# A change to a kernel

A Trainium2 kernel in raw Bass. Each change is traced through the code before it is run; then its result is given, and at the end why.

## The inputs

From the reference program:

~~~python
kernel_name = 'mk_adaln_ffn_d1_seqx_r4_5d9366'
~~~

The reference program's inputs, by name, type and shape:

~~~text
x: float32 [8, 256, 256]
cond_256: float32 [8, 64]
L0_cond_q_right: float32 [4, 64]
L0_cond_spectral_gate: float32 [1, 1, 1, 64]
L0_ffn_router_w: float32 [256, 8]
L0_ffn_router_b: float32 [8]
L0_ffn_w1: float32 [8, 256, 2048]
L0_ffn_b1: float32 [8, 2048]
L0_ffn_w2: float32 [8, 1024, 256]
L0_ffn_b2: float32 [8, 256]
~~~

## The kernel

This version passes the check below. Parts that the changes do not touch are left out, as marked.

~~~python
import concourse.bass as bass
from concourse import mybir
from contextlib import ExitStack
def adaln_moe_ffn_kernel(nc, x, cond, q_right, gate, router_w, router_b, w1, b1, w2, b2, out):
    F32 = mybir.dt.float32
    F32R = mybir.dt.float32r
    BF16 = mybir.dt.bfloat16
    I32 = mybir.dt.int32
    U32 = mybir.dt.uint32
    ALU = mybir.AluOpType
    ACT = mybir.ActivationFunctionType
    AX = mybir.AxisListType
    P = 128
    BATCH, SEQ, DIM = x.shape
    TOK = BATCH * SEQ
    NB = TOK // P
    NE = router_w.shape[1]
    HID = w2.shape[1]
    QC = 4
    QD = DIM // QC
    KH = DIM // P
    JH = QD // KH
    NC = HID // P
    ITEM = 256
    NSUB = ITEM // P
    STEP = 64
    NSTEP = ITEM // STEP
    MAX_ITEMS = TOK // ITEM + NE - 1
    TAB = MAX_ITEMS + 3
    UNIT = 1024
    W1U = KH * 2 * HID // UNIT
    W2U = HID // P * DIM // UNIT
    WU = W1U + W2U
    CPU2 = UNIT // DIM
    RING = 4
    BIG = 4096
# ... lines 37 to 40 left out
    with ctx:
        def sb(name, cols, dt=F32, rows=P):
            return ctx.enter_context(nc.sbuf_tensor(name, [rows, cols], dt))
        def ps(name):
            return ctx.enter_context(nc.psum_tensor(name, [P, 512], F32))
        def sem(name):
            return ctx.enter_context(nc.semaphore(name))
# ... lines 48 to 50 left out
        arena = sb("arena", NB * DIM)
        x_tok = arena[:, :].rearrange("p (n d) -> p n d", n=NB)
# ... lines 53 to 64 stand in the diff
        b1_rows = sb("b1_rows", P)
        b1_t = sb("b1_t", P)
        b1_cur = sb("b1_cur", 2 * NC)
        b2_all = sb("b2_all", NE * DIM)
        g_cur = sb("g_cur", NSUB, I32)
# ... lines 70 to 76 stand in the diff
        ones16 = sb("ones16", P, BF16)
        ones = sb("ones", P)
# ... lines 79 to 83 left out
        mask_j = sb("mask_j", JH)
        mask_c = sb("mask_c", QC)
        q_rows = sb("q_rows", QD, rows=13)
# ... lines 87 to 89 left out
        nrm = sb("nrm", 4 * KH * 2)
        mats = sb("mats", 2 * KH * 16)
# ... lines 92 to 99 stand in the diff
        lg = sb("lg", NB * NE)
        eq = sb("eq", NB * NE)
        mx = sb("mx", NB)
# ... lines 103 to 107 left out
        slot = sb("slot", NB, I32)
        slot_q = sb("slot_q", NB, I32)
        slot_r = sb("slot_r", NB, I32)
        idx_f = sb("idx_f", 3 * TAB * NSUB)
        def part(a, at, cols):
            return a[:, at:at + cols]
# ... lines 114 to 121 stand in the diff
        xr_ps = ps("xr_ps")
        rt_ps = ps("rt_ps")
        consts_ready = sem("consts_ready")
        pool_chain = sem("pool_chain")
        dve_chain = sem("dve_chain")
        q_loaded = sem("q_loaded")
        small_loaded = sem("small_loaded")
        b2_loaded = sem("b2_loaded")
        x_loaded = [sem(f"x_loaded{g}") for g in range(4)]
        w_loaded = [sem(f"w_loaded{u}") for u in range(WU)]
        q_repeated = sem("q_repeated")
        q_spread = sem("q_spread")
# ... lines 134 to 147 stand in the diff
        slots_ready = sem("slots_ready")
        idx_summed = sem("idx_summed")
        ctrl_ready = sem("ctrl_ready")
        idx_ready = sem("idx_ready")
        w1_hi_done = sem("w1_hi_done")
        w2_hi_done = sem("w2_hi_done")
        w1_split = sem("w1_split")
        w2_split = sem("w2_split")
        gathered = sem("gathered")
        scattered = sem("scattered")
        xb_done = sem("xb_done")
        xg_turned = sem("xg_turned")
# ... lines 160 to 163 left out
        b1_cur_done = sem("b1_cur_done")
# ... lines 165 to 169 left out
        mm2_done = sem("mm2_done")
        y_done = sem("y_done")
        block = ctx.enter_context(nc.Block())
        def w_col(parity, unit):
            return parity * (WU * UNIT) + unit * UNIT
        def f_steps(w):
            return w & 3
        def f_two(w):
            return (w >> 1) & 1
        def f_prep(w):
            return (w >> 2) & 1
        def f_first(w):
            return (w >> 3) & 1
        def f_expert(w):
            return (w >> 4).with_bounds(min_val=0, max_val=NE - 1)
# ... lines 185 to 196 stand in the diff
            w1_v = w1.rearrange("e (m k) (ag f) -> e m (k ag) f", k=KH, ag=2)
            w2_v = w2.rearrange("e (h c p) d -> e h p c d", h=W2U, p=P)
            def load_unit(e, u):
                if u < W1U:
                    dst = w_raw[:, u * UNIT:(u + 1) * UNIT].rearrange("p (b f) -> p b f", b=2 * KH)
                    sp.dma_start(dst, w1_v[e, :, :, u * 256:(u + 1) * 256]).then_inc(w_loaded[u], 16)
                else:
                    dst = w_raw[:, u * UNIT:(u + 1) * UNIT].rearrange("p (c d) -> p c d", d=DIM)
# ... lines 205 to 210 stand in the diff
                        sp.wait_ge(w1_split, e * W1U - (W1U - u - 1))
                    else:
                        sp.wait_ge(w2_split, e * W2U - (W2U - (u - W1U) - 1))
                    load_unit(e, u)
        @block.gpsimd
        def _(pool):
            count = [0]
            def link(ins):
                count[0] += 1
                ins.then_inc(pool_chain, 1)
                pool.wait_ge(pool_chain, count[0])
            nc.gpsimd.memset(ones[:, :], 1.0).then_inc(pool_chain, 1)
# ... lines 223 to 228 left out
            nc.gpsimd.affine_select(out=ident[:, :], in_=ones[:, :], compare_op=ALU.is_equal, fill=0.0,
                                    base=0, pattern=[[-1, P]], channel_multiplier=1).then_inc(consts_ready, 1)
            left = ((1, -1, -1, -1), (1, 1, -1, 1), (1, 1, 1, -1), (1, -1, 1, 1))
            right = ((1, -1, -1, -1), (1, 1, 1, -1), (1, -1, 1, 1), (1, 1, -1, 1))
            for a in range(QC):
                for b in range(QC):
# ... lines 235 to 237 left out
                    last = nc.gpsimd.memset(sgn_r[:, a * 16 + b * 4 + m:a * 16 + b * 4 + m + 1],
                                            float(right[a][b] * conj))
# ... lines 240 to 245 stand in the diff
                                    base=-1, pattern=[[1, P]], channel_multiplier=-1).then_inc(consts_ready, 1)
            def lo_unit(parity, u, done, hi_done, n_hi):
                pool.wait_ge(hi_done, n_hi)
                nc.gpsimd.tensor_tensor(w_lo[:, bass.ds(w_col(parity, u), UNIT)],
                                        w_raw[:, u * UNIT:(u + 1) * UNIT],
                                        w_hi[:, bass.ds(w_col(parity, u), UNIT)].bitcast(F32),
                                        ALU.subtract).then_inc(done, 1)
            for u in range(W1U):
                lo_unit(0, u, w1_split, w1_hi_done, u + 1)
            pool.wait_ge(idx_ready, 1)
            pool.wait_ge(ctrl_ready, 1)
            last_item = load_last(pool)
            row_bound = pool.to_reg(TOK - 1)
            def issue_gather(idx):
                for s in range(NSUB):
                    nc.gpsimd.indirect_dma_start(
                        out=xg[:, s * DIM:(s + 1) * DIM], out_offset=None, in_=x_flat,
                        in_offset=bass.IndirectOffsetOnAxis(ap=idx[:, s:s + 1], axis=0),
# ... lines 264 to 270 stand in the diff
                    b2_all[:, bass.ds(e * DIM, DIM)].unsqueeze(1).to_broadcast([P, NSUB, DIM]),
                    ALU.add).then_inc(xb_done, 1)
            issue_gather(g_idx[:, 0:NSUB])
            pool.wait_ge(b2_loaded, 16)
            pool.wait_ge(gathered, 16 * NSUB)
            add_b2(0, load_word(pool, 0))
            pool.wait_ge(xb_done, 1)
            pool.wait_ge(xg_turned, 1)
            issue_gather(g_idx[:, NSUB:2 * NSUB])
# ... lines 280 to 289 stand in the diff
                    nc.gpsimd.indirect_dma_start(
# ... lines 291 to 336 stand in the diff
                                     ACT.Copy).then_inc(w1_hi_done if u < W1U else w2_hi_done, 1)
            for u in range(WU):
# ... lines 339 to 345 stand in the diff
            last_item = load_last(act)
            def gates(i, c, n):
                act.wait_ge(mm1_done, i * NC + (c + 1))
                nc.scalar.activation(sig[:, c % RING, 0:n], pair[c % RING][:, ITEM:ITEM + n], ACT.Sigmoid,
                                     bias=b1_cur[:, NC + c:NC + c + 1]).then_inc(sig_done, 1)
            def hi_u(i, g, n):
# ... lines 352 to 382 stand in the diff
                        with act.If(f_two(word) > 0):
                            item(i, word, ITEM, True)
# ... lines 385 to 392 left out
        def _(dve):
            count = [0]
            def link(ins):
                count[0] += 1
                ins.then_inc(dve_chain, 1)
                dve.wait_ge(dve_chain, count[0])
            V = nc.vector
            dve.wait_ge(q_loaded, 48)
            for k in range(KH):
# ... lines 402 to 408 stand in the diff
            V.tensor_scalar(m4i[:, :], iota[:, 0:TAB], -float(NSTEP), None, ALU.mult)
            dve.wait_ge(q_spread, 1)
# ... lines 411 to 417 left out
            V.tensor_scalar(nrm[:, 0:4], nrm[:, 0:4], EPS, None, ALU.add).then_inc(sums_ready, 1)
# ... lines 419 to 429 left out
            for k in range(KH):
                V.tensor_tensor(
                    prod[:, k * 64:(k + 1) * 64].rearrange("p (c d b) -> p c d b", c=QC, d=QC),
                    ml[:, k].rearrange("p (c b) -> p c b", c=QC).unsqueeze(2).to_broadcast([P, QC, QC, QC]),
                    mr[:, k].rearrange("p (b d) -> p d b", b=QC).unsqueeze(1).to_broadcast([P, QC, QC, QC]),
                    ALU.mult).then_inc(dve_chain, 1)
# ... lines 436 to 445 stand in the diff
            link(V.tensor_tensor(nrm[:, 8:12], nrm[:, 8:12], nrm[:, 4:8], ALU.add))
            link(V.tensor_scalar(nrm[:, 8:12], nrm[:, 8:12], 0.5, None, ALU.mult))
            link(V.reciprocal(nrm[:, 12:16], nrm[:, 8:12]))
# ... lines 449 to 470 stand in the diff
            rev3 = rev[:, :].unsqueeze(1).to_broadcast([P, NB, NE])
# ... lines 472 to 478 stand in the diff
            link(V.tensor_tensor(eq3, eq3, rev3, ALU.mult))
            link(V.tensor_reduce(mx[:, :], eq3, AX.X, ALU.max))
            V.tensor_tensor(oh[:, :].rearrange("p (e n) -> p n e", n=NB), rev3,
                            mx[:, :].unsqueeze(2).to_broadcast([P, NB, NE]), ALU.is_equal).then_inc(oh_ready, 1)
# ... lines 483 to 500 left out
            link(V.tensor_tensor(gex3, gex3, off.unsqueeze(2).to_broadcast([P, NE, NB]), ALU.add))
            link(V.tensor_tensor(pos[:, :], prefix, gex[:, :], ALU.add))
# ... lines 503 to 513 stand in the diff
                                 slot_q[:, :].unsqueeze(2).to_broadcast([P, NB, TS]), ALU.is_equal))
# ... lines 515 to 520 stand in the diff
                                     for a in range(4))
            i_bc = iota[:, 0:TAB].unsqueeze(2).to_broadcast([P, TAB, NE])
            rem, steps, first, prep, expert, word, tmp3 = (cv[:, a * TAB:(a + 1) * TAB] for a in range(7))
# ... lines 524 to 537 left out
            V.tensor_reduce(steps, tmp_s, AX.X, ALU.add)
# ... lines 539 to 562 stand in the diff
            copy_xt(0)
            split_x(0)
            def gated(i, c, n):
                dve.wait_ge(sig_done, i * NC + (c + 1))
                V.scalar_tensor_tensor(u32[:, c, 0:n], pair[c % RING][:, 0:n], b1_cur[:, c:c + 1],
                                       sig[:, c % RING, 0:n], ALU.add, ALU.mult).then_inc(pair_free, 1)
            def lo_u(i, g, n):
                dve.wait_ge(u_hi_done, i * (NC // 2) + (g + 1))
                uv = [u[:, 2 * g * ITEM:(2 * g + 2) * ITEM].rearrange("p (c t) -> p c t", c=2)[:, :, 0:n]
                      for u in (u_lo, u_hi)]
                V.tensor_tensor(uv[0], u32[:, 2 * g:2 * g + 2, 0:n], uv[1].bitcast(F32), ALU.subtract)\
                    .then_inc(u_lo_done, 1)
            def lo_unit(parity, u, n_hi):
                dve.wait_ge(w1_hi_done, n_hi)
# ... lines 577 to 623 stand in the diff
                        with dve.Else():
                            item(i, word, P, True)
                    with dve.Else():
                        with dve.If(f_two(word) > 0):
# ... lines 628 to 685 stand in the diff
            last.then_inc(idx_summed, 1)
            def turn_item(i):
                pe.wait_ge(gathered, i * (16 * NSUB) + 16 * NSUB)
                if not (isinstance(i, int) and i == 0):
                    pe.wait_ge(xg_t_done, i)
                for k in range(KH):
                    for s in range(NSUB):
                        xk = xg[:, s * DIM:(s + 1) * DIM].rearrange("p (m k) -> p k m", k=KH)
                        last = T.transpose(xt_ps[:, k * ITEM + s * P:k * ITEM + (s + 1) * P], xk[:, k], ident[:, :])
                last.then_inc(xg_turned, 1)
            def rotate(i):
                pe.wait_ge(xg_t_done, i + 1)
                if not (isinstance(i, int) and i == 0):
                    pe.wait_ge(xr_lo_done, i)
                for k in range(KH):
                    last = T.matmul(xr_ps[:, k * ITEM:(k + 1) * ITEM], rot[:, k * P:(k + 1) * P],
                                    xg_t[:, k * ITEM:(k + 1) * ITEM], start=True, stop=True)
                last.then_inc(rotated, 1)
            pe.wait_ge(idx_ready, 1)
            turn_item(0)
# ... lines 706 to 717 stand in the diff
                    for ag in range(2):
# ... lines 719 to 787 stand in the diff
def kernel(**inputs):
# ... lines 789 to 805 left out
~~~

## The check

Each version is built for the chip and then run in the instruction-level simulator with its race detector on. The run must end, and the outputs must be finite and agree with the reference within bounds. A version can fail by a data race, a semaphore race, a deadlock, NaN or inf, wrong values, a read of memory that it has not written, or a refusal by the build. The simulator fills memory that was never written with NaN and refuses most reads of bytes that still belong to an earlier tile. The race detector takes semaphore waits and drains, with what follows from them, as order. Queue order serves between TensorE's matmuls and transposes, except in the row-tile case below; on another engine it does not order a compute instruction's write after an earlier compute instruction's read, whatever the distance. It also counts as data races, when nothing orders them, two engines on one PSUM bank and 32-partition quadrant, reads included; two matmuls from different row tiles of one tiling mode into one bank and quadrant; and two Pool instructions in which different Q7 cores both read or both write the same 16 partitions, the cores being counted from each operand's start partition. A wait on an engine's compute instruction covers its earlier compute instructions. Most reads of SBUF or PSUM bytes last written under another tensor's name are refused, padding included.

## Change 1, to the kernel above

~~~diff
--- before.py
+++ after.py
@@ -53,12 +53,12 @@
         u32 = arena[:, 0:NC * ITEM].rearrange("p (c t) -> p c t", c=NC)
         sig = arena[:, NC * ITEM:NC * ITEM + RING * ITEM].rearrange("p (c t) -> p c t", c=RING)
         arena_t = sb("arena_t", NB * DIM)
-        x_t = arena_t[:, :].rearrange("p (n k t) -> p n k t", n=NB, k=KH)
-        xb = arena_t[:, 0:4 * NSUB * DIM]
+        x_t = arena_t[:, :].rearrange("p (k t) -> p k t", k=KH)
+        xb = arena_t[:, 0:2 * NSUB * DIM]
         u_hi = sb("u_hi", NC * ITEM, F32R)
         u_lo = sb("u_lo", NC * ITEM, F32R)
-        xr_hi = sb("xr_hi", 2 * KH * ITEM, F32R)
-        xr_lo = sb("xr_lo", 2 * KH * ITEM, F32R)
+        xr_hi = sb("xr_hi", KH * ITEM, F32R)
+        xr_lo = sb("xr_lo", KH * ITEM, F32R)
         xg = sb("xg", NSUB * DIM)
         xg_t = sb("xg_t", KH * ITEM)
         y_out = sb("y_out", NSUB * DIM)
@@ -70,7 +70,7 @@
         s_cur = sb("s_cur", NSUB, I32)
         g_idx = sb("g_idx", TAB * NSUB, I32)
         s_idx = sb("s_idx", TAB * NSUB, I32)
-        ctrl = sb("ctrl", 2 + TAB, I32)
+        ctrl = sb("ctrl", 1 + TAB, I32)
         ident = sb("ident", P)
         iota = sb("iota", P)
         lower = sb("lower", P, BF16)
@@ -92,8 +92,11 @@
         prod = sb("prod", KH * 64)
         r_full = sb("r_full", KH * 16)
         coef = sb("coef", KH * QC)
+        coef_t = sb("coef_t", KH * QC)
         rot = sb("rot", KH * P)
         rot_t = sb("rot_t", KH * P)
+        logits_t = sb("logits_t", TOK, rows=NE)
+        iota16 = sb("iota16", P, BF16)
         wr = sb("wr", KH * NE)
         wr_rot = sb("wr_rot", KH * NE)
         rb = sb("rb", NE)
@@ -114,8 +117,8 @@
         ct = part(arena, NC * ITEM + RING * ITEM, 4 * TAB * NE)
         cv = part(arena, NC * ITEM + RING * ITEM + 4 * TAB * NE, 8 * TAB)
         q_oh = part(arena, NC * ITEM + RING * ITEM + 4 * TAB * NE + 8 * TAB, NB * TAB * NSUB // 2).bitcast(BF16)
-        slot_oh = part(arena_t, 4 * NSUB * DIM, NB * P // 2).bitcast(BF16).rearrange("p (n r) -> p n r", n=NB)
-        q_val = part(arena_t, 4 * NSUB * DIM + NB * P // 2, NB * TAB * NSUB).bitcast(BF16)
+        slot_oh = part(arena_t, 2 * NSUB * DIM, NB * P // 2).bitcast(BF16).rearrange("p (n r) -> p n r", n=NB)
+        q_val = part(arena_t, 2 * NSUB * DIM + NB * P // 2, NB * TAB * NSUB).bitcast(BF16)
         pair = [ps(f"pair{b}") for b in range(RING)]
         y_ps = ps("y_ps")
         xt_ps = ps("xt_ps")
@@ -134,14 +137,15 @@
         sums_ready = sem("sums_ready")
         roots_ready = sem("roots_ready")
         rot_ready = sem("rot_ready")
-        rot_turned = sem("rot_turned")
         rot_t_ready = sem("rot_t_ready")
         wr_turned = sem("wr_turned")
         wr_ready = sem("wr_ready")
         b1_turned = sem("b1_turned")
+        b1_t_done = sem("b1_t_done")
         x_turned = sem("x_turned")
-        x_t_even = sem("x_t_even")
-        x_t_odd = sem("x_t_odd")
+        x_t_done = sem("x_t_done")
+        logits_t_ready = sem("logits_t_ready")
+        logits_t_done = sem("logits_t_done")
         logits_ready = sem("logits_ready")
         oh_ready = sem("oh_ready")
         ranks_ready = sem("ranks_ready")
@@ -185,12 +189,10 @@
         def load_last(eng):
             return eng.value_load(ctrl[0:1, 0:1], min_val=NE - 1, max_val=MAX_ITEMS - 1)
         def load_word(eng, i):
-            return eng.value_load(ctrl[0:1, bass.ds(i + 2, 1)], min_val=0, max_val=127)
+            return eng.value_load(ctrl[0:1, bass.ds(i + 1, 1)], min_val=0, max_val=127)
         @block.sync
         def _(sp):
             sp.dma_start(q_rows[0:8, :], cond).then_inc(q_loaded, 16)
-            sp.dma_start(q_rows[8:12, :], q_right).then_inc(q_loaded, 16)
-            sp.dma_start(q_rows[12:13, :], gate.rearrange("a b c j -> (a b c) j")).then_inc(q_loaded, 16)
             xv = x_flat.rearrange("(p n) d -> p n d", p=P)
             for g in range(4):
                 sp.dma_start(x_tok[:, 4 * g:4 * g + 4, :], xv[:, 4 * g:4 * g + 4, :]).then_inc(x_loaded[g], 16)
@@ -205,6 +207,7 @@
                     sp.dma_start(dst, w2_v[e, u - W1U]).then_inc(w_loaded[u], 16)
             for u in range(WU):
                 load_unit(0, u)
+            sp.dma_start(b2_all[:, :], b2.rearrange("e d -> (e d)").partition_broadcast(P)).then_inc(b2_loaded, 16)
             with sp.Fori(1, NE) as e:
                 for u in range(WU):
                     if u < W1U:
@@ -240,6 +243,8 @@
             last.then_inc(consts_ready, 1)
             nc.gpsimd.iota(iota[:, :], pattern=[[1, P]], base=0, channel_multiplier=0,
                            allow_small_or_imprecise_dtypes=True).then_inc(consts_ready, 1)
+            nc.gpsimd.iota(iota16[:, :], pattern=[[1, P]], base=0, channel_multiplier=0,
+                           allow_small_or_imprecise_dtypes=True).then_inc(consts_ready, 1)
             nc.gpsimd.iota(pcol[:, :], pattern=[[0, 1]], base=1, channel_multiplier=1,
                            allow_small_or_imprecise_dtypes=True).then_inc(consts_ready, 1)
             nc.gpsimd.affine_select(out=lower[:, :], in_=ones16[:, :], compare_op=ALU.is_ge, fill=0.0,
@@ -264,7 +269,7 @@
                         bounds_check=row_bound, oob_is_err=False).then_inc(gathered, 16)
             def add_b2(i, word):
                 e = f_expert(word)
-                dst = xb[:, bass.ds((i & 3) * (NSUB * DIM), NSUB * DIM)]
+                dst = xb[:, bass.ds((i & 1) * (NSUB * DIM), NSUB * DIM)]
                 nc.gpsimd.tensor_tensor(
                     dst.rearrange("p (s d) -> p s d", s=NSUB),
                     xg[:, :].rearrange("p (s d) -> p s d", s=NSUB),
@@ -280,10 +285,27 @@
             for u in range(W2U):
                 lo_unit(0, W1U + u, w2_split, w2_hi_done, u + 1)
             base = count[0]
-            def scatter(i, step):
+            def item(i, first=False):
+                word = load_word(pool, i)
+                if not first:
+                    pool.wait_ge(scattered, i * (16 * NSUB))
+                pool.wait_ge(gathered, i * (16 * NSUB) + 32 * NSUB)
+                add_b2(i + 1, load_word(pool, i + 1))
+                pool.wait_ge(xb_done, i + 2)
+                pool.wait_ge(xg_turned, i + 2)
+                nc.gpsimd.tensor_copy(g_cur[:, :], g_idx[:, bass.ds(i * NSUB + 2 * NSUB, NSUB)])\
+                    .then_inc(pool_chain, 1)
+                step = pool.to_reg(i * 2 + (base + 1))
+                pool.wait_ge(idx_ready, 1)
+                pool.wait_ge(pool_chain, step)
+                issue_gather(g_cur)
+                with pool.If(f_prep(word) > 0):
+                    e = f_expert(word)
+                    for u in range(W2U):
+                        lo_unit((e + 1) & 1, W1U + u, w2_split, w2_hi_done, e * W2U + W2U + u + 1)
                 pool.wait_ge(y_done, i + 1)
                 nc.gpsimd.tensor_copy(s_cur[:, :], s_idx[:, bass.ds(i * NSUB, NSUB)]).then_inc(pool_chain, 1)
-                step = pool.to_reg(step)
+                step = pool.to_reg(i * 2 + (base + 2))
                 pool.wait_ge(idx_ready, 1)
                 pool.wait_ge(pool_chain, step)
                 for s in range(NSUB):
@@ -291,46 +313,32 @@
                         out=out_flat, out_offset=bass.IndirectOffsetOnAxis(ap=s_cur[:, s:s + 1], axis=0),
                         in_=y_out[:, s * DIM:(s + 1) * DIM], in_offset=None,
                         bounds_check=row_bound, oob_is_err=False).then_inc(scattered, 16)
-            def item(i):
-                word = load_word(pool, i)
-                if not isinstance(i, int):
-                    pool.wait_ge(scattered, i * (16 * NSUB) - 16 * NSUB)
-                pool.wait_ge(gathered, i * (16 * NSUB) + 32 * NSUB)
-                add_b2(i + 1, load_word(pool, i + 1))
-                pool.wait_ge(xb_done, i + 2)
-                pool.wait_ge(xg_turned, i + 2)
-                nc.gpsimd.tensor_copy(g_cur[:, :], g_idx[:, bass.ds(i * NSUB + 2 * NSUB, NSUB)])\
-                    .then_inc(pool_chain, 1)
-                step = base + 1 if isinstance(i, int) and i == 0 else pool.to_reg(i * 2 + base)
-                pool.wait_ge(idx_ready, 1)
-                pool.wait_ge(pool_chain, step)
-                issue_gather(g_cur)
-                if not (isinstance(i, int) and i == 0):
-                    scatter(i - 1, i * 2 + (base + 1))
-                with pool.If(f_prep(word) > 0):
-                    e = f_expert(word)
-                    for u in range(W2U):
-                        lo_unit((e + 1) & 1, W1U + u, w2_split, w2_hi_done, e * W2U + W2U + u + 1)
-            item(0)
-            item(1)
-            with pool.Fori(2, MAX_ITEMS) as i:
+            item(0, first=True)
+            with pool.Fori(1, MAX_ITEMS) as i:
                 with pool.If(i <= last_item):
                     item(i)
-            scatter(last_item, last_item * 2 + (base + 2))
             pool.wait_ge(scattered, last_item * (16 * NSUB) + 16 * NSUB)
             pool.wait_ge(gathered, last_item * (16 * NSUB) + 48 * NSUB)
         @block.scalar
         def _(act):
+            act.dma_start(q_rows[8:12, :], q_right).then_inc(q_loaded, 16)
+            act.dma_start(q_rows[12:13, :], gate.rearrange("a b c j -> (a b c) j")).then_inc(q_loaded, 16)
             act.dma_start(wr[:, :], router_w.rearrange("(m k) e -> m (k e)", k=KH)).then_inc(small_loaded, 16)
             act.dma_start(rb[:, :], router_b.partition_broadcast(P)).then_inc(small_loaded, 16)
             act.dma_start(b1_rows[:, :], b1.rearrange("e (c f) -> (e c) f", f=P)).then_inc(small_loaded, 16)
-            act.dma_start(b2_all[:, :], b2.rearrange("e d -> (e d)").partition_broadcast(P)).then_inc(b2_loaded, 16)
-            act.wait_ge(sums_ready, 1)
-            nc.scalar.activation(nrm[:, 4:8], nrm[:, 0:4], ACT.Sqrt).then_inc(roots_ready, 1)
-            for f in range(1, NB // 2, 2):
+            for f in range(NB // 2):
+                if f == 2:
+                    act.wait_ge(sums_ready, 1)
+                    nc.scalar.activation(nrm[:, 4:8], nrm[:, 0:4], ACT.Sqrt).then_inc(roots_ready, 1)
                 act.wait_ge(x_turned, f + 1)
-                nc.scalar.activation(arena_t[:, f * 512:(f + 1) * 512], pair[f % RING][:, :], ACT.Copy)\
-                    .then_inc(x_t_odd, 1)
+                nc.scalar.activation(x_t[:, f % 2, (f // 2) * 512:(f // 2 + 1) * 512], pair[f % RING][:, :], ACT.Copy)\
+                    .then_inc(x_t_done, 1)
+            act.wait_ge(b1_turned, 1)
+            nc.scalar.activation(b1_t[:, :], y_ps[:, 0:P], ACT.Copy).then_inc(b1_t_done, 1)
+            for g in range(4):
+                act.wait_ge(logits_t_ready, g + 1)
+                nc.scalar.activation(logits_t[:, g * 512:(g + 1) * 512], (xt_ps, xr_ps)[g % 2][0:NE, :], ACT.Copy)\
+                    .then_inc(logits_t_done, 1)
             def hi_unit(parity, u, n_loaded):
                 act.wait_ge(w_loaded[u], n_loaded)
                 nc.scalar.activation(w_hi[:, bass.ds(w_col(parity, u), UNIT)], w_raw[:, u * UNIT:(u + 1) * UNIT],
@@ -339,7 +347,7 @@
                 hi_unit(0, u, 16)
             def split_x(i):
                 act.wait_ge(rotated, i + 1)
-                nc.scalar.activation(xr_hi[:, bass.ds((i & 1) * (KH * ITEM), KH * ITEM)], xr_ps[:, :], ACT.Copy)\
+                nc.scalar.activation(xr_hi[:, :], xr_ps[:, :], ACT.Copy)\
                     .then_inc(xr_hi_done, 1)
             split_x(0)
             act.wait_ge(ctrl_ready, 1)
@@ -352,31 +360,18 @@
                 act.wait_ge(pair_free, i * NC + (RING + 2 * g + 2))
                 nc.scalar.activation(u_hi[:, 2 * g * ITEM:(2 * g + 2) * ITEM].rearrange("p (c t) -> p c t", c=2)[:, :, 0:n],
                                      u32[:, 2 * g:2 * g + 2, 0:n], ACT.Copy).then_inc(u_hi_done, 1)
-            def item(i, word, n, prep, first=False):
-                e = 0 if first else f_expert(word)
+            def item(i, word, n, prep):
+                e = f_expert(word)
                 act.wait_ge(b1_cur_done, e + 1)
-                for c in range(RING):
+                for c in range(NC):
                     gates(i, c, n)
-                    if prep and c < W1U:
+                    if prep and c < WU:
                         hi_unit((e + 1) & 1, c, e * 16 + 32)
-                split_x(i + 1)
-                if not first:
-                    act.wait_ge(mm2_done, i)
-                hi_u(i, 0, n)
-                hi_u(i, 1, n)
-                for c in range(RING, NC):
-                    gates(i, c, n)
-                    if prep and c - RING < W2U:
-                        hi_unit((e + 1) & 1, W1U + c - RING, e * 16 + 32)
-                    if c % 2 == 1 and c > RING + 1:
+                    if c % 2 == 0 and c > 0:
                         hi_u(i, c // 2 - 1, n)
                 hi_u(i, NC // 2 - 1, n)
-            word = load_word(act, 0)
-            with act.If(f_two(word) > 0):
-                item(0, word, ITEM, True, first=True)
-            with act.Else():
-                item(0, word, P, True, first=True)
-            with act.Fori(1, MAX_ITEMS) as i:
+                split_x(i + 1)
+            with act.Fori(0, MAX_ITEMS) as i:
                 with act.If(i <= last_item):
                     word = load_word(act, i)
                     with act.If(f_prep(word) > 0):
@@ -402,7 +397,7 @@
                 V.tensor_copy(q_rep[:, k * P:(k + 1) * P].rearrange("r (c j) -> r c j", c=QC),
                               q_rows[:, :].rearrange("r (j k) -> r k j", k=KH)[:, k].unsqueeze(1)
                               .to_broadcast([13, QC, JH])).then_inc(q_repeated, 1)
-            dve.wait_ge(consts_ready, 5)
+            dve.wait_ge(consts_ready, 6)
             V.tensor_reduce(mask_j[:, :], ident[:, :].rearrange("p (c j) -> p j c", c=QC), AX.X, ALU.add)
             V.tensor_reduce(mask_c[:, :], ident[:, :].rearrange("p (c j) -> p c j", c=QC), AX.X, ALU.add)
             V.tensor_scalar(rev[:, :], iota[:, 0:NE], -1.0, float(NE), ALU.mult, ALU.add)
@@ -436,10 +431,16 @@
             count[0] += KH
             dve.wait_ge(dve_chain, count[0])
             link(V.tensor_reduce(r_full[:, :], prod[:, :].rearrange("p (e b) -> p e b", b=QC), AX.X, ALU.add))
-            link(V.tensor_tensor(prod[:, 0:KH * 16].rearrange("p (e d) -> p e d", d=QC),
-                                 r_full[:, :].rearrange("p (e d) -> p e d", d=QC),
-                                 mask_c[:, :].unsqueeze(1).to_broadcast([P, KH * QC, QC]), ALU.mult))
-            link(V.tensor_reduce(coef[:, :], prod[:, 0:KH * 16].rearrange("p (e d) -> p e d", d=QC), AX.X, ALU.add))
+            r4 = r_full[:, :].rearrange("p (k c d) -> p k c d", k=KH, c=QC)
+            mc = mask_c[:, :].unsqueeze(1).to_broadcast([P, QC, QC])
+            pt = prod[:, 0:KH * 16].rearrange("p (k d c) -> p k d c", k=KH, d=QC)
+            pc = prod[:, KH * 16:2 * KH * 16].rearrange("p (k c d) -> p k c d", k=KH, c=QC)
+            for k in range(KH):
+                V.tensor_tensor(pt[:, k], r4[:, k].rearrange("p c d -> p d c"), mc, ALU.mult)
+                last = V.tensor_tensor(pc[:, k], r4[:, k], mc, ALU.mult)
+            link(last)
+            V.tensor_reduce(coef_t[:, :], pt.rearrange("p k d c -> p (k d) c"), AX.X, ALU.add)
+            link(V.tensor_reduce(coef[:, :], pc.rearrange("p k c d -> p (k c) d"), AX.X, ALU.add))
             dve.wait_ge(roots_ready, 1)
             link(V.reciprocal(nrm[:, 8:12], nrm[:, 4:8]))
             link(V.tensor_tensor(nrm[:, 8:12], nrm[:, 8:12], nrm[:, 0:4], ALU.mult))
@@ -449,22 +450,15 @@
             i3 = nrm[:, 12:16].rearrange("p (k s) -> p k s", k=KH)
             link(V.tensor_tensor(nrm[:, 0:2], i3[:, :, 0], i3[:, :, 1], ALU.mult))
             link(V.tensor_tensor(nrm[:, 0:2], nrm[:, 0:2], q3[:, :, 12], ALU.mult))
-            c3 = coef[:, :].rearrange("p (k c) -> p k c", k=KH)
-            link(V.tensor_tensor(c3, c3, nrm[:, 0:2].unsqueeze(2).to_broadcast([P, KH, QC]), ALU.mult))
-            for k in range(KH):
-                V.tensor_tensor(rot[:, k * P:(k + 1) * P].rearrange("p (c j) -> p c j", c=QC),
-                                mask_j[:, :].unsqueeze(1).to_broadcast([P, QC, JH]),
-                                c3[:, k].unsqueeze(2).to_broadcast([P, QC, JH]), ALU.mult).then_inc(rot_ready, 1)
-            dve.wait_ge(rot_turned, 1)
-            V.tensor_copy(rot_t[:, :], rt_ps[:, 0:KH * P]).then_inc(rot_t_ready, 1)
-            for f in range(0, NB // 2, 2):
-                if f == 4:
-                    dve.wait_ge(wr_turned, 1)
-                    V.tensor_copy(wr_rot[:, :], rt_ps[:, 256:256 + KH * NE]).then_inc(wr_ready, 1)
-                dve.wait_ge(x_turned, f + 1)
-                V.tensor_copy(arena_t[:, f * 512:(f + 1) * 512], pair[f % RING][:, :]).then_inc(x_t_even, 1)
-            dve.wait_ge(b1_turned, 1)
-            V.tensor_copy(b1_t[:, :], y_ps[:, 0:P])
+            for cf, mat, ready in ((coef_t, rot_t, rot_t_ready), (coef, rot, rot_ready)):
+                c3 = cf[:, :].rearrange("p (k c) -> p k c", k=KH)
+                link(V.tensor_tensor(c3, c3, nrm[:, 0:2].unsqueeze(2).to_broadcast([P, KH, QC]), ALU.mult))
+                for k in range(KH):
+                    V.tensor_tensor(mat[:, k * P:(k + 1) * P].rearrange("p (c j) -> p c j", c=QC),
+                                    mask_j[:, :].unsqueeze(1).to_broadcast([P, QC, JH]),
+                                    c3[:, k].unsqueeze(2).to_broadcast([P, QC, JH]), ALU.mult).then_inc(ready, 1)
+            dve.wait_ge(wr_turned, 1)
+            V.tensor_copy(wr_rot[:, :], rt_ps[:, 256:256 + KH * NE]).then_inc(wr_ready, 1)
             ne = "p (n e) -> p n e"
             lg3 = lg[:, :].rearrange(ne, n=NB)
             eq3 = eq[:, :].rearrange(ne, n=NB)
@@ -472,7 +466,7 @@
             dve.wait_ge(small_loaded, 48)
             dve.wait_ge(logits_ready, 1)
             dve.sem_inc(pair_free, RING)
-            link(V.tensor_tensor(lg3, xt_ps[:, 0:NB * NE].rearrange(ne, n=NB),
+            link(V.tensor_tensor(lg3, rt_ps[:, 0:NB * NE].rearrange(ne, n=NB),
                                  rb[:, :].unsqueeze(1).to_broadcast([P, NB, NE]), ALU.add))
             link(V.tensor_reduce(mx[:, :], lg3, AX.X, ALU.max))
             link(V.tensor_tensor(eq3, lg3, mx[:, :].unsqueeze(2).to_broadcast([P, NB, NE]), ALU.is_ge))
@@ -503,11 +497,13 @@
             link(V.tensor_tensor(pos[:, :], pos[:, :], oh[:, :], ALU.mult))
             link(V.tensor_reduce(mx[:, :], pos[:, :].rearrange("p (e n) -> p n e", n=NB), AX.X, ALU.add))
             link(V.tensor_copy(slot[:, :], mx[:, :]))
-            link(V.tensor_single_scalar(slot_q[:, :], slot[:, :], 7, ALU.arith_shift_right))
+            V.tensor_single_scalar(slot_q[:, :], slot[:, :], 7, ALU.arith_shift_right)
             link(V.tensor_single_scalar(slot_r[:, :], slot[:, :], P - 1, ALU.bitwise_and))
+            link(V.tensor_copy(mx[:, :], slot_r[:, :]))
             TS = TAB * NSUB
-            V.tensor_tensor(slot_oh, iota[:, :].unsqueeze(1).to_broadcast([P, NB, P]),
-                            slot_r[:, :].unsqueeze(2).to_broadcast([P, NB, P]), ALU.is_equal).then_inc(slots_ready, 1)
+            for n in range(NB):
+                last = V.tensor_scalar(slot_oh[:, n, :], iota16[:, :], mx[:, n:n + 1], None, ALU.is_equal)
+            last.then_inc(slots_ready, 1)
             q_oh3 = q_oh[:, :].rearrange("p (n q) -> p n q", n=NB)
             q_val4 = q_val[:, :].rearrange("p (n s q) -> p n s q", n=NB, s=2)
             link(V.tensor_tensor(q_oh3, iota[:, 0:TS].unsqueeze(1).to_broadcast([P, NB, TS]),
@@ -515,6 +511,14 @@
             V.tensor_scalar(q_val4[:, :, 0, :], q_oh3, pcol[:, :], None, ALU.mult).then_inc(slots_ready, 1)
             V.tensor_tensor(q_val4[:, :, 1, :], q_oh3, iota[:, 0:NB].unsqueeze(2).to_broadcast([P, NB, TS]),
                             ALU.mult).then_inc(slots_ready, 1)
+            dve.wait_ge(idx_summed, 1)
+            link(V.tensor_copy(idx_f[:, 0:2 * TS], y_ps[:, 0:2 * TS]))
+            V.tensor_scalar(idx_f[:, 2 * TS:3 * TS], idx_f[:, 0:TS], 0.0, float(BIG), ALU.is_equal, ALU.mult)
+            link(V.scalar_tensor_tensor(idx_f[:, 0:TS], idx_f[:, 0:TS], float(NB), idx_f[:, TS:2 * TS],
+                                        ALU.mult, ALU.add))
+            V.tensor_scalar(g_idx[:, :], idx_f[:, 0:TS], -float(NB), 0.0, ALU.add, ALU.max)
+            V.scalar_tensor_tensor(s_idx[:, :], idx_f[:, 0:TS], -float(NB), idx_f[:, 2 * TS:3 * TS],
+                                   ALU.add, ALU.add).then_inc(idx_ready, 1)
             def over_items(ap):
                 return ap.unsqueeze(1).to_broadcast([P, TAB, NE])
             le_s, le_e, eq_s, tmp = (ct[:, a * TAB * NE:(a + 1) * TAB * NE].rearrange("p (i e) -> p i e", e=NE)
@@ -539,24 +543,14 @@
             link(V.tensor_scalar(expert, expert, float(NE - 1), 16.0, ALU.min, ALU.mult))
             link(V.scalar_tensor_tensor(word, first, 8.0, expert, ALU.mult, ALU.add))
             link(V.scalar_tensor_tensor(word, prep, 4.0, word, ALU.mult, ALU.add))
-            V.memset(ctrl[:, 1:2], 0)
             V.tensor_scalar(ctrl[:, 0:1], tend[:, NE - 1:NE], -1.0, None, ALU.add)
-            V.tensor_tensor(ctrl[:, 2:2 + TAB], word, steps, ALU.add).then_inc(ctrl_ready, 1)
-            dve.wait_ge(idx_summed, 1)
-            link(V.tensor_copy(idx_f[:, 0:2 * TS], y_ps[:, 0:2 * TS]))
-            V.tensor_scalar(idx_f[:, 2 * TS:3 * TS], idx_f[:, 0:TS], 0.0, float(BIG), ALU.is_equal, ALU.mult)
-            link(V.scalar_tensor_tensor(idx_f[:, 0:TS], idx_f[:, 0:TS], float(NB), idx_f[:, TS:2 * TS],
-                                        ALU.mult, ALU.add))
-            V.tensor_scalar(g_idx[:, :], idx_f[:, 0:TS], -float(NB), 0.0, ALU.add, ALU.max)
-            V.scalar_tensor_tensor(s_idx[:, :], idx_f[:, 0:TS], -float(NB), idx_f[:, 2 * TS:3 * TS],
-                                   ALU.add, ALU.add).then_inc(idx_ready, 1)
+            V.tensor_tensor(ctrl[:, 1:1 + TAB], word, steps, ALU.add).then_inc(ctrl_ready, 1)
             def copy_xt(i):
                 dve.wait_ge(xg_turned, i + 1)
                 V.tensor_copy(xg_t[:, :], xt_ps[:, :]).then_inc(xg_t_done, 1)
             def split_x(i):
                 dve.wait_ge(xr_hi_done, i + 1)
-                here = bass.ds((i & 1) * (KH * ITEM), KH * ITEM)
-                V.tensor_tensor(xr_lo[:, here], xr_ps[:, :], xr_hi[:, here].bitcast(F32), ALU.subtract)\
+                V.tensor_tensor(xr_lo[:, :], xr_ps[:, :], xr_hi[:, :].bitcast(F32), ALU.subtract)\
                     .then_inc(xr_lo_done, 1)
             dve.wait_ge(ctrl_ready, 1)
             last_item = load_last(dve)
@@ -577,47 +571,32 @@
                 V.tensor_tensor(w_lo[:, bass.ds(w_col(parity, u), UNIT)], w_raw[:, u * UNIT:(u + 1) * UNIT],
                                 w_hi[:, bass.ds(w_col(parity, u), UNIT)].bitcast(F32), ALU.subtract)\
                     .then_inc(w1_split, 1)
-            def add_rows(i, s_two):
-                def rows(n):
-                    dve.wait_ge(mm2_done, i + 1)
-                    V.tensor_tensor(y_out[:, 0:n], y_ps[:, 0:n], xb[:, bass.ds((i & 3) * (NSUB * DIM), n)],
-                                    ALU.add).then_inc(y_done, 1)
-                with dve.If(s_two > 0):
-                    rows(NSUB * DIM)
-                with dve.Else():
-                    rows(DIM)
-            def item(i, word, n, prep, first=False):
-                e = 0 if first else f_expert(word)
+            def add_rows(i, n):
+                dve.wait_ge(mm2_done, i + 1)
+                dve.wait_ge(xb_done, i + 2)
+                V.tensor_tensor(y_out[:, 0:n], y_ps[:, 0:n], xb[:, bass.ds((i & 1) * (NSUB * DIM), n)],
+                                ALU.add).then_inc(y_done, 1)
+            def item(i, word, n, prep):
+                e = f_expert(word)
                 dve.wait_ge(b1_cur_done, e + 1)
-                for c in range(RING):
+                for c in range(NC):
                     gated(i, c, n)
-                    if prep and c < W1U:
-                        lo_unit((e + 1) & 1, c, e * W1U + (W1U + c + 1))
-                split_x(i + 1)
-                if not first:
-                    dve.wait_ge(xb_done, i + 2)
-                    add_rows(i - 1, f_two(load_word(dve, i - 1)))
-                lo_u(i, 0, n)
-                lo_u(i, 1, n)
-                for c in range(RING, NC):
-                    gated(i, c, n)
-                    if c % 2 == 1 and c > RING + 1:
+                    if c == RING:
+                        copy_xt(i + 1)
+                    if prep and 0 < c <= W1U:
+                        lo_unit((e + 1) & 1, c - 1, e * W1U + (W1U + c))
+                    if c % 2 == 0 and c > 0:
                         lo_u(i, c // 2 - 1, n)
                 lo_u(i, NC // 2 - 1, n)
-            V.tensor_copy(b1_cur[:, :], b1_t[:, 0:2 * NC]).then_inc(b1_cur_done, 1)
-            copy_xt(1)
-            word = load_word(dve, 0)
-            with dve.If(f_two(word) > 0):
-                item(0, word, ITEM, True, first=True)
-            with dve.Else():
-                item(0, word, P, True, first=True)
-            with dve.Fori(1, MAX_ITEMS) as i:
+                split_x(i + 1)
+                add_rows(i, n * NSUB * DIM // ITEM)
+            dve.wait_ge(b1_t_done, 1)
+            with dve.Fori(0, MAX_ITEMS) as i:
                 with dve.If(i <= last_item):
                     word = load_word(dve, i)
                     with dve.If(f_first(word) > 0):
                         e = f_expert(word)
                         V.tensor_copy(b1_cur[:, :], b1_t[:, bass.ds(e * (2 * NC), 2 * NC)]).then_inc(b1_cur_done, 1)
-                    copy_xt(i + 1)
                     with dve.If(f_prep(word) > 0):
                         with dve.If(f_two(word) > 0):
                             item(i, word, ITEM, True)
@@ -628,58 +607,51 @@
                             item(i, word, ITEM, False)
                         with dve.Else():
                             item(i, word, P, False)
-            dve.wait_ge(scattered, last_item * (16 * NSUB))
-            add_rows(last_item, f_two(load_word(dve, last_item)))
         @block.tensor
         def _(pe):
             T = nc.tensor
-            pe.wait_ge(consts_ready, 5)
+            pe.wait_ge(consts_ready, 6)
             pe.wait_ge(q_repeated, KH)
             for k in range(KH):
                 last = T.matmul(rt_ps[:, k * 16:(k + 1) * 16], q_rep[:, k * P:(k + 1) * P], ident[0:13, 0:16],
                                 start=True, stop=True)
             last.then_inc(q_spread, 1)
-            def turn_x(f):
+            pe.wait_ge(small_loaded, 48)
+            T.transpose(y_ps[:, 0:P], b1_rows[:, :], ident[:, :]).then_inc(b1_turned, 1)
+            for f in range(NB // 2):
                 if f >= RING:
-                    if f % 2 == 0:
-                        pe.wait_ge(x_t_even, (f - RING) // 2 + 1)
-                    else:
-                        pe.wait_ge(x_t_odd, (f - RING) // 2 + 1)
+                    pe.wait_ge(x_t_done, f - RING + 1)
                 pe.wait_ge(x_loaded[f // 2], 16)
-                for a in range(2):
-                    n = 2 * f + a
-                    xk = x_tok[:, n, :].rearrange("p (m k) -> p k m", k=KH)
-                    for k in range(KH):
-                        last = T.transpose(pair[f % RING][:, (2 * a + k) * P:(2 * a + k + 1) * P], xk[:, k], ident[:, :])
+                for a in range(4):
+                    xk = x_tok[:, 4 * (f // 2) + a, :].rearrange("p (m k) -> p k m", k=KH)
+                    last = T.transpose(pair[f % RING][:, a * P:(a + 1) * P], xk[:, f % 2], ident[:, :])
                 last.then_inc(x_turned, 1)
-            for f in range(RING):
-                turn_x(f)
-            pe.wait_ge(rot_ready, KH)
-            for k in range(KH):
-                last = T.transpose(rt_ps[:, k * P:(k + 1) * P], rot[:, k * P:(k + 1) * P], ident[:, :])
-            last.then_inc(rot_turned, 1)
-            pe.wait_ge(small_loaded, 48)
-            pe.wait_ge(rot_t_ready, 1)
+            pe.wait_ge(rot_t_ready, KH)
             for k in range(KH):
                 last = T.matmul(rt_ps[:, 256 + k * NE:256 + (k + 1) * NE], rot_t[:, k * P:(k + 1) * P],
                                 wr[:, k * NE:(k + 1) * NE], start=True, stop=True)
             last.then_inc(wr_turned, 1)
-            T.transpose(y_ps[:, 0:P], b1_rows[:, :], ident[:, :]).then_inc(b1_turned, 1)
-            for f in range(RING, NB // 2):
-                turn_x(f)
             pe.wait_ge(wr_ready, 1)
-            pe.wait_ge(x_t_even, NB // 4)
-            pe.wait_ge(x_t_odd, NB // 4)
+            for g in range(4):
+                pe.wait_ge(x_t_done, 2 * g + 2)
+                if g >= 2:
+                    pe.wait_ge(logits_t_done, g - 1)
+                for k in range(KH):
+                    last = T.matmul((xt_ps, xr_ps)[g % 2][0:NE, :], wr_rot[:, k * NE:(k + 1) * NE],
+                                    x_t[:, k, g * 512:(g + 1) * 512], start=(k == 0), stop=(k == KH - 1))
+                last.then_inc(logits_t_ready, 1)
             for n in range(NB):
-                for k in range(KH):
-                    last = T.matmul(xt_ps[:, n * NE:(n + 1) * NE], x_t[:, n, k, :], wr_rot[:, k * NE:(k + 1) * NE],
-                                    start=(k == 0), stop=(k == KH - 1))
+                if n % 4 == 0:
+                    pe.wait_ge(logits_t_done, n // 4 + 1)
+                last = T.transpose(rt_ps[:, n * NE:(n + 1) * NE], logits_t[:, n * P:(n + 1) * P], ident[0:NE, 0:NE])
             last.then_inc(logits_ready, 1)
             pe.wait_ge(oh_ready, 1)
+            pe.wait_ge(logits_t_done, 4)
             T.matmul(xr_ps[:, 0:P], lower[:, :], oh[:, :], start=True, stop=True)
             T.matmul(xr_ps[:, P:2 * P], ones16[:, :], oh[:, :], start=True, stop=True).then_inc(ranks_ready, 1)
             TS = TAB * NSUB
             pe.wait_ge(slots_ready, 3)
+            pe.wait_ge(b1_t_done, 1)
             for n in range(NB):
                 last = T.matmul(y_ps[:, 0:2 * TS], slot_oh[:, n, :], q_val[:, n * 2 * TS:(n + 1) * 2 * TS],
                                 start=(n == 0), stop=(n == NB - 1))
@@ -706,12 +678,13 @@
             rotate(0)
             pe.wait_ge(ctrl_ready, 1)
             last_item = load_last(pe)
-            def first_product(i, e, parity, steps, chunks):
+            def first_product(i, e, parity, steps):
                 n = steps * STEP
-                x_at = (i & 1) * (KH * ITEM)
-                for c in chunks:
+                for c in range(NC):
                     if c == 0:
                         pe.wait_ge(xr_lo_done, i + 1)
+                    if c == RING:
+                        turn_item(i + 1)
                     if c % 2 == 0:
                         pe.wait_ge(w1_split, e * W1U + (c // 2 + 1))
                     pe.wait_ge(pair_free, i * NC + (c + 1))
@@ -719,69 +692,51 @@
                         dst = pair[c % RING][:, ag * ITEM:ag * ITEM + n]
                         for k in range(KH):
                             at = w_col(parity, c // 2) + k * 512 + ag * 256 + (c % 2) * P
-                            xh = xr_hi[:, bass.ds(x_at + k * ITEM, n)]
-                            xl = xr_lo[:, bass.ds(x_at + k * ITEM, n)]
+                            xh = xr_hi[:, k * ITEM:k * ITEM + n]
+                            xl = xr_lo[:, k * ITEM:k * ITEM + n]
                             T.matmul(dst, w_hi[:, at:at + P], xh, start=(k == 0), stop=False)
                             T.matmul(dst, w_hi[:, at:at + P], xl, start=False, stop=False)
                             last = T.matmul(dst, w_lo[:, at:at + P], xh, start=False, stop=(k == KH - 1))
                     last.then_inc(mm1_done, 1)
-            def by_size(i, word, chunks, first=False):
-                e = 0 if first else f_expert(word)
-                steps = f_steps(word)
-                def sizes(parity):
-                    with pe.If(steps < 2):
-                        with pe.If(steps < 1):
-                            first_product(i, e, parity, 1, chunks)
-                        with pe.Else():
-                            first_product(i, e, parity, 2, chunks)
-                    with pe.Else():
-                        with pe.If(steps < 3):
-                            first_product(i, e, parity, 3, chunks)
-                        with pe.Else():
-                            first_product(i, e, parity, 4, chunks)
-                if first:
-                    sizes(0)
-                    return
-                with pe.If((e & 1) < 1):
-                    sizes(0)
-                with pe.Else():
-                    sizes(1)
-            def second_product(i, word):
-                e = f_expert(word)
-                w_at = (e & 1) * (WU * UNIT)
-                def block_of_tokens(s, last_block):
+            def second_product(i, e, parity, blocks):
+                for s in range(blocks):
                     for c in range(NC):
                         if s == 0 and c % CPU2 == 0:
                             pe.wait_ge(w2_split, e * W2U + (c // CPU2 + 1))
                         if s == 0 and c % 2 == 0:
                             pe.wait_ge(u_lo_done, i * (NC // 2) + (c // 2 + 1))
-                        wv = bass.ds(w_at + (W1U + c // CPU2) * UNIT + (c % CPU2) * DIM, DIM)
+                        at = w_col(parity, W1U + c // CPU2) + (c % CPU2) * DIM
+                        wv = slice(at, at + DIM)
                         uv = slice(c * ITEM + s * P, c * ITEM + (s + 1) * P)
                         dst = y_ps[:, s * DIM:(s + 1) * DIM]
                         T.matmul(dst, u_hi[:, uv], w_hi[:, wv], start=(c == 0), stop=False)
                         T.matmul(dst, u_hi[:, uv], w_lo[:, wv], start=False, stop=False)
                         last = T.matmul(dst, u_lo[:, uv], w_hi[:, wv], start=False, stop=(c == NC - 1))
-                    if last_block:
-                        last.then_inc(mm2_done, 1)
-                with pe.If(f_two(word) > 0):
-                    block_of_tokens(0, False)
-                    block_of_tokens(1, True)
+                last.then_inc(mm2_done, 1)
+            def item(i, word, parity):
+                e = f_expert(word)
+                steps = f_steps(word)
+                with pe.If(steps < 2):
+                    with pe.If(steps < 1):
+                        first_product(i, e, parity, 1)
+                    with pe.Else():
+                        first_product(i, e, parity, 2)
+                    rotate(i + 1)
+                    second_product(i, e, parity, 1)
                 with pe.Else():
-                    block_of_tokens(0, True)
-            word = load_word(pe, 0)
-            turn_item(1)
-            by_size(0, word, range(0, RING), first=True)
-            rotate(1)
-            by_size(0, word, range(RING, NC), first=True)
-            with pe.Fori(1, MAX_ITEMS) as i:
+                    with pe.If(steps < 3):
+                        first_product(i, e, parity, 3)
+                    with pe.Else():
+                        first_product(i, e, parity, 4)
+                    rotate(i + 1)
+                    second_product(i, e, parity, 2)
+            with pe.Fori(0, MAX_ITEMS) as i:
                 with pe.If(i <= last_item):
                     word = load_word(pe, i)
-                    turn_item(i + 1)
-                    by_size(i, word, range(0, RING))
-                    rotate(i + 1)
-                    second_product(i - 1, load_word(pe, i - 1))
-                    by_size(i, word, range(RING, NC))
-            second_product(last_item, load_word(pe, last_item))
+                    with pe.If((f_expert(word) & 1) < 1):
+                        item(i, word, 0)
+                    with pe.Else():
+                        item(i, word, 1)
 _INS = ['x', 'cond_256', 'L0_cond_q_right', 'L0_cond_spectral_gate', 'L0_ffn_router_w', 'L0_ffn_router_b',
         'L0_ffn_w1', 'L0_ffn_b1', 'L0_ffn_w2', 'L0_ffn_b2']
 _OUTS = [((8, 256, 256), 'float32')]
~~~

### Trace

1. The hunks in order.
 - Storage: `x_t` becomes (k t); `xb` goes from four slots to two; `xr_hi`/`xr_lo` go to one slot; `ctrl` loses a column; `coef_t`, `logits_t`, `iota16` are new; `slot_oh`/`q_val` move down in `arena_t`.
 - Semaphores: `rot_turned`, `x_t_even`, `x_t_odd` go; `b1_t_done`, `x_t_done`, `logits_t_ready`, `logits_t_done` come.
 - SP/ACT: the `q_rows` loads are split over two queues; the `b2_all` load moves to SP.
 - Pool: `iota16`; each item scatters its own rows at its end.
 - ACT: evicts every x bank, b1 and the transposed logits; the item loop starts at 0.
 - DVE: `rot_t` is built directly; per-n `slot_oh`; the index block precedes the control block; item reordered.
 - PE: `logits_t` in `xt_ps`/`xr_ps`, transposed into `rt_ps`; `second_product(i)` runs in item i.

2. Constants. `b1_rows` holds 128 rows and words reach 127, so NE=8, NC=8, HID=1024, DIM=256, NB=16, W1U=4, W2U=2, WU=6, MAX_ITEMS=15, TAB=18, TS=36. In `arena_t`, `xb` is 0:1024, `slot_oh` 1024:2048, `q_val` 2048:2624, all disjoint.

3. Space. Large tensors: arenas 32768, u 16384, xr 4096, xg/xg_t/y_out 6144, w_raw 24576, w_hi and w_lo 98304, b2_all 8192, logits_t 8192, together 198656 bytes. Small ones (b1, constants, rot pair, q_rep, prod, lg, eq, idx) add about 10 KiB, giving roughly 209000 against about 212800. A few small declarations are left out; of those named by use, oh, gex and pos add about 1.3 KiB. Net growth is about 4.3 KiB. The sum appears to fit, with a narrow margin.

4. Start-up counts. `q_loaded` still gets 3×16=48. `consts_ready` increments: ident, signs, iota, iota16, pcol, lower = 6; both waits say 6. `small_loaded` keeps three loads, and `b2_loaded` one.

5. Is `rot_t` the transpose of `rot`? `pc[k,c,d]=r[c,d]*mask_c[d]` reduces over d to r[c,cp], the old `coef`. `pt[k,d,c]=r[c,d]*mask_c[c]` reduces to r[cp,d]. With the j-diagonal mask that is the transpose, and the scale `nrm[:, 0:2]` depends only on j, since `q_rep` repeats over c. `link(last)` covers all the multiplies. pt 0:32 and pc 32:64 lie inside prod's 128, whose earlier read was linked. `rot` is no longer waited on by PE through `rot_ready`; `wr_ready` comes from a later DVE instruction and covers it.

6. Bank `rt_ps`. DVE's reads of the spread q all precede `rot_t_ready`, which PE awaits (KH) before the wr matmul. DVE copies after `wr_turned`; PE awaits `wr_ready` before anything further. The final transposes [8,128]→[128,8] follow, and DVE reads after `logits_ready`. Nothing overlaps.

7. x transposes. f=0 writes k=0 of tiles 0..3 into pair[0]; f=1 k=1; f=4 awaits `x_t_done`≥1 before refilling pair[0]; f=7 awaits 4. ACT puts f at `x_t[:, f%2, (f//2)*512:...]`. Logit group g awaits 2g+2, exactly both k halves. Group 2 overwrites `xt_ps` after `logits_t_done`≥1, group 3 `xr_ps` after 2. Transpose n awaits n//4+1. Ranks into `xr_ps` await 4. Could ACT and DVE block each other at f==2? `sums_ready` needs only q_spread, issued by PE before any x transpose, so no.

8. b1: transposed into `y_ps`, copied by ACT, and PE awaits `b1_t_done` before the index matmul there; DVE awaits it before reading `b1_t`.

9. Slots. `mx` is rewritten from `slot_r` under link and after the linked read of `mx`. `slot_oh` overlays `x_t`, whose PE reads precede `logits_ready`. bf16 iota values to 127 are exact. Both index inputs complete under `slots_ready`=3. `ctrl[:,0]` is followed by the increment on the later instruction, and word i sits at i+1 in both writer and readers; the largest read is 16 of 19 columns.

10. Pool item trips. Item 0: gathered≥64, add_b2(1) into slot 1, xg_turned≥2, chain base+1, gather(2), then y_done≥1, chain base+2, scatter. Item 1: scattered≥32, gathered≥96, add_b2(2) into slot 0. Is slot 0 still read by DVE's add_rows(0)? y_done≥1 was awaited in item 0, so no. y_out: DVE's add_rows(i) awaits xb_done≥i+2, which Pool produces only after scattered≥32i. Final gathered: (last+3)·32 = last·32+96, matching.

11. Cycle in item i? PE does c=0..3 and turn_item(i+1), which needs gather(i+1), issued in item i−1 (or the preface) ahead of its y_done wait, and xg_t_done≥i+1 from copy_xt(i). DVE copies at c=4 after gated(4); PE's chunk 4 follows the turn without needing that copy. ACT at c=2 runs hi_u(0), needing gated(1); DVE reaches lo_u(0) at c=2. DVE's lo_unit(c−1) awaits w1_hi_done 4e+4+c, produced at ACT's c−1. Pool's W2 parts await hi units from c=4,5, before y_done. rotate(i+1) needs copy_xt(i+1), already past. No cycle appears.

12. Single-buffered operands. `xr_hi` is rewritten after rotated≥i+2, behind first_product(i) on PE. `xr_ps` is rewritten after xr_lo_done≥i+1. `u_hi`, `u_lo` and `u32`: item i's writers wait through mm1_done ≥8i+1, which covers second_product(i−1), itself behind u_lo_done. `y_ps`: second_product(i) awaits u_lo_done from DVE work after add_rows(i−1). `b1_cur` rewriting by DVE follows lo_u(i−1,3), whose u_hi_done required all gated of item i−1. Same-engine write-after-read is thus closed by semaphores. Prep weights of parity e+1 are overwritten after mm1_done of the item, beyond PE's reads for expert e−1, if prep sits on an expert's first item; that line is left out.

13. Item 0 now uses runtime f_first and f_prep. The old Pool code already used f_prep of word 0 while ACT forced True, so it must be 1. The `first` formula is left out; f_first already triggered the copy for every later expert.

14. add_rows width: n=256 gives 512, n=128 gives 256, matching blocks 2 and 1 by steps.

15. Forecast: no fault is found. The riskiest new access is the reuse of the two `xb` slots and `y_out`, closed by `pool.wait_ge(y_done, i + 1)` and `dve.wait_ge(xb_done, i + 2)`. Residual doubt rests on space and the unseen `first`. A pass is expected.

Verdict before the run: it passes the check (chance of passing: 85 in 100).

### Result

The version failed with a semaphore race.

~~~text
SemaphoreRace: DVE (I-1138) increments semaphore 139:w1_split from 4 to 5 and is not ordered after SP (I-3177)'s wait for it >= 2, which can be met by Pool (I-167) (incremented it to 2) and also by this update: on hardware the wait may pass after either.
~~~

## Trying a fix

DVE's update of `w1_split` from 4 to 5 can meet SP's wait for 2, which Pool's second unit should meet. SP waits for 1 to 4 at e=1. In item 0, DVE's first `lo_unit` follows `gated(0, 1)` and `w1_hi_done` >= 5; these bring order only after PE's wait for 1 and SP's reload of unit 0. Before the change, `copy_xt(1)` ran first: gather 1 is issued behind Pool's wait for `xb_done`, so all four Pool units were complete. Moving it to `c == RING` lost that order. PE's wait for 2 is exposed likewise. DVE's increments must follow Pool's four; one wait before the item loop covers every reader and keeps the new chunk order.

~~~diff
--- before.py
+++ after.py
@@ -592,4 +592,5 @@
                 add_rows(i, n * NSUB * DIM // ITEM)
             dve.wait_ge(b1_t_done, 1)
+            dve.wait_ge(w1_split, W1U)
             with dve.Fori(0, MAX_ITEMS) as i:
                 with dve.If(i <= last_item):
~~~

Pool's four units need only ACT's initial `hi_unit` calls, so the wait ends without help from DVE's item loop. Afterwards every DVE increment of `w1_split` follows Pool's counts 1 to 4, on which the early waits of SP and PE rest; later counts are in DVE order. No storage or count changes. The remaining risk is a second fault behind this one, in the reordered items or the left-out lines; the recounted buffers show none. Chance of passing: 87 in 100.

The patched version passed the check.

The pass bears out that the added wait orders DVE's item loop behind Pool's four start-up splits, and the check found no second fault; the patched version was not run on a chip. It cures the fault. It orders a little more than the rule asks: `gated(0, 0)`, which needs no such order, now also waits for the last split. The same wait could stand inside `lo_unit`, ahead of its subtract; that was not run. The try's "must follow Pool's four" names one of two ways: order after the waits of SP and PE would serve as well.

## Why change 1 failed

The deciding rule: for a wait for at least a count, an increment that it did not count, but that could also meet it, must be ordered after the wait, or after the increments that it counted. For such an increment, order after neither is a race. Before the change, Pool's wait on its own `xb_done`, ahead of the second gather, protected these lines through `copy_xt(1)`, since a wait on an engine's compute instruction covers its earlier compute instructions. The first gather gives no such order: Pool issues it after the splits without waiting for their completion.

Chip harm is unclear. If DVE's update met the wait early, SP could overwrite `w_raw` unit 1 under Pool's read. The Trainium skill's GPSIMD Engine Reference says that Q7 cores may lag one another, but the path from Pool's first split to DVE's update is long; that the harm is therefore unlikely is an inference, not run.

The trace in hindsight. Step 11 passed over the place. It noted "DVE copies at c=4 after gated(4)" and checked only for a cycle; the order that the moved copy used to supply was not listed. No step counted who increments `w1_split`.

The change puts `if c == RING:` before `copy_xt(i + 1)`, while `lo_unit` starts at c=1. Comparing these lines with SP's waits for e=1 would have shown the race.

Step 15's "no fault is found" falls with this. Step 11's `w1_hi_done` count of 4e+4+c is right, but on SP's side it orders only the matching reload and those before it.

To carry over. When a wait is moved on an engine that shares a counting semaphore with another engine, list both producers' increments. For each wait for a count, check that every increment which it did not count, but that could also meet it, still comes after that wait, or after the completion, not just the issue, of the increments that it counted.
